# A change to a kernel

A Trainium2 kernel in raw Bass. Each change is traced through the code before it is run; then its result is given, and at the end why.

## The reference

~~~python
import numpy as np
import jax
import jax.numpy as jnp
def _softmax(x, axis=-1):
    return jax.nn.softmax(x, axis=axis)
def _gelu(x):
    return jax.nn.gelu(x, approximate=True)
def _silu(x):
    return jax.nn.silu(x)
def _sigmoid(x):
    return jax.nn.sigmoid(x)
def _layernorm(x, axis=-1, eps=1e-05):
    m = jnp.mean(x, axis=axis, keepdims=True)
    v = jnp.var(x, axis=axis, keepdims=True)
    return (x - m) / jnp.sqrt(v + eps)
def _scatter_add(tgt, idx, src, axis=0):
    return tgt.at[idx].add(src)
def _segment_sum(src, seg, n):
    return jax.ops.segment_sum(src, seg, n)
kernel_name = 'mk_conv_attn_hybrid_d2_conv_nchw512_r2_15d6fb'
def setup_inputs(seed: int=0):
    np.random.seed(seed)
    _w = jnp.asarray
    def _rec_inputs():
        import jax
        import jax.numpy as jnp
        _gk = jax.random.key(seed)
        x = 7.22e-05 + 1 * jax.random.normal(jax.random.fold_in(_gk, 1), (4, 256, 32, 32), jnp.float32)
        return x
    x = _rec_inputs()
    def _L0_conv_setup():
        import jax, jax.numpy as jnp
        import numpy as np
        B, C, H, W = (4, 256, 32, 32)
        RED = 8
        MID = C // RED
        key = jax.random.key(seed)
        ks = jax.random.split(key, 7)
        s = 0.02
        return {'x': jax.random.normal(ks[0], (B, C, H, W), dtype=jnp.float32), 'Wq': jax.random.normal(ks[1], (MID, C), dtype=jnp.float32) * s, 'bq': jnp.zeros((MID,), dtype=jnp.float32), 'Wk': jax.random.normal(ks[2], (MID, C), dtype=jnp.float32) * s, 'bk': jnp.zeros((MID,), dtype=jnp.float32), 'Wv': jax.random.normal(ks[3], (C, C), dtype=jnp.float32) * s, 'bv': jnp.zeros((C,), dtype=jnp.float32), 'alpha': jnp.ones((1,), dtype=jnp.float32)}
    _L0_conv_all = _L0_conv_setup()
    _L0_conv_in = {k: v for k, v in _L0_conv_all.items() if k in ('Wq', 'bq', 'Wk', 'bk', 'Wv', 'bv', 'alpha')}
    del _L0_conv_all
    def _L1_attn_setup():
        import jax, jax.numpy as jnp
        import numpy as np
        key = jax.random.key(seed)
        k1, k2 = jax.random.split(key)
        x = jax.random.normal(k1, (4, 1024, 256), dtype=jnp.float32)
        proxy = jax.random.normal(k2, (16, 256), dtype=jnp.float32)
        return {'x': x, 'proxy': proxy}
    _L1_attn_all = _L1_attn_setup()
    _L1_attn_in = {k: v for k, v in _L1_attn_all.items() if k in ('proxy',)}
    del _L1_attn_all
    def _L1_ffn_setup():
        import jax, jax.numpy as jnp
        import numpy as np
        E = 8
        TOP_K = 2
        H = 256
        DFF = 1024
        B, S = (4, 1024)
        key = jax.random.key(seed)
        k0, k1, k2, k3 = jax.random.split(key, 4)
        return {'hidden_states': jax.random.normal(k0, (B, S, H), jnp.float32), 'gate_w': jax.random.normal(k1, (E, H), jnp.float32) * 0.01, 'w1': jax.random.normal(k2, (E, H, DFF), jnp.float32) * (1.0 / np.sqrt(H)), 'b1': jnp.zeros((E, DFF), jnp.float32), 'w2': jax.random.normal(k3, (E, DFF, H), jnp.float32) * (1.0 / np.sqrt(DFF)), 'b2': jnp.zeros((E, H), jnp.float32)}
    _L1_ffn_all = _L1_ffn_setup()
    _L1_ffn_in = {k: v for k, v in _L1_ffn_all.items() if k in ('gate_w', 'w1', 'b1', 'w2', 'b2')}
    del _L1_ffn_all
    return {'x': x, 'L0_conv_Wq': _L0_conv_in['Wq'], 'L0_conv_bq': _L0_conv_in['bq'], 'L0_conv_Wk': _L0_conv_in['Wk'], 'L0_conv_bk': _L0_conv_in['bk'], 'L0_conv_Wv': _L0_conv_in['Wv'], 'L0_conv_bv': _L0_conv_in['bv'], 'L0_conv_alpha': _L0_conv_in['alpha'], 'L1_attn_proxy': _L1_attn_in['proxy'], 'L1_ffn_gate_w': _L1_ffn_in['gate_w'], 'L1_ffn_w1': _L1_ffn_in['w1'], 'L1_ffn_b1': _L1_ffn_in['b1'], 'L1_ffn_w2': _L1_ffn_in['w2'], 'L1_ffn_b2': _L1_ffn_in['b2']}
def reference(x, L0_conv_Wq, L0_conv_bq, L0_conv_Wk, L0_conv_bk, L0_conv_Wv, L0_conv_bv, L0_conv_alpha, L1_attn_proxy, L1_ffn_gate_w, L1_ffn_w1, L1_ffn_b1, L1_ffn_w2, L1_ffn_b2):
    import jax
    import jax.numpy as jnp
    def _L0_conv_ref(x, Wq, bq, Wk, bk, Wv, bv, alpha):
        import jax, jax.numpy as jnp
        import numpy as np
        B, C, H, W = (4, 256, 32, 32)
        RED = 8
        MID = C // RED
        b, c, h, w = x.shape
        n = h * w
        xf = x.reshape(b, c, n)
        q = jnp.einsum('mc,bcn->bmn', Wq, xf) + bq[None, :, None]
        k = jnp.einsum('mc,bcn->bmn', Wk, xf) + bk[None, :, None]
        v = jnp.einsum('oc,bcn->bon', Wv, xf) + bv[None, :, None]
        energy = jnp.einsum('bmi,bmj->bij', q, k)
        wmat = jax.nn.softmax(energy, axis=-1)
        y = jnp.einsum('bcj,bij->bci', v, wmat)
        y = y.reshape(b, c, h, w)
        return alpha[0] * y + x
    def _L1_attn_ref(x, proxy):
        import jax, jax.numpy as jnp
        import numpy as np
        num_proxies = proxy.shape[0]
        prods = jnp.einsum('pd,bsd->bps', proxy, x)
        y = jnp.cumsum(prods[..., None] * x[:, None, :, :], axis=2)
        w = jax.nn.softmax(prods / jnp.sqrt(jnp.float32(num_proxies)), axis=1)
        out = jnp.einsum('bps,bpsd->bsd', w, y)
        return out
    def _L1_ffn_ref(hidden_states, gate_w, w1, b1, w2, b2):
        import jax, jax.numpy as jnp
        import numpy as np
        E = 8
        TOP_K = 2
        H = 256
        DFF = 1024
        B, S = (4, 1024)
        b, s, h = hidden_states.shape
        flat = hidden_states.reshape(-1, h)
        logits = flat @ gate_w.T
        top_vals, top_idx = jax.lax.top_k(logits, TOP_K)
        top_w = jax.nn.softmax(top_vals, axis=-1)
        combine = jnp.sum(jax.nn.one_hot(top_idx, E, dtype=flat.dtype) * top_w[..., None], axis=1)
        out = jnp.zeros_like(flat)
        for e in range(E):
            hdn = jax.nn.gelu(flat @ w1[e] + b1[e])
            out = out + combine[:, e:e + 1] * (hdn @ w2[e] + b2[e])
        return out.reshape(b, s, h)
    def _gn(v, G=32, eps=1e-05):
        B_, C_, H_, W_ = v.shape
        g = v.reshape(B_, G, C_ // G, H_, W_)
        m = jnp.mean(g, axis=(2, 3, 4), keepdims=True)
        s = jnp.var(g, axis=(2, 3, 4), keepdims=True)
        return ((g - m) / jnp.sqrt(s + eps)).reshape(v.shape)
    def _ln_c(v, eps=1e-06):
        m = jnp.mean(v, axis=1, keepdims=True)
        s = jnp.var(v, axis=1, keepdims=True)
        return (v - m) / jnp.sqrt(s + eps)
    def _ln_t(v, eps=1e-05):
        m = jnp.mean(v, axis=-1, keepdims=True)
        s = jnp.var(v, axis=-1, keepdims=True)
        return (v - m) / jnp.sqrt(s + eps)
    def _to_tokens(v):
        B_, C_, H_, W_ = v.shape
        return v.reshape(B_, C_, H_ * W_).transpose(0, 2, 1)
    def _from_tokens(t, like):
        B_, C_, H_, W_ = like.shape
        return t.transpose(0, 2, 1).reshape(B_, C_, H_, W_)
    x = _L0_conv_ref(x, L0_conv_Wq, L0_conv_bq, L0_conv_Wk, L0_conv_bk, L0_conv_Wv, L0_conv_bv, L0_conv_alpha)
    t = _to_tokens(x)
    t = t + _L1_attn_ref(_ln_t(t), L1_attn_proxy)
    t = t + _L1_ffn_ref(_ln_t(t), L1_ffn_gate_w, L1_ffn_w1, L1_ffn_b1, L1_ffn_w2, L1_ffn_b2)
    x = _from_tokens(t, x)
    return x
_drawn_inputs = setup_inputs
def setup_inputs(seed=0):
    import zlib
    import numpy as np
    out = dict(_drawn_inputs(seed))
    spreads = {'L0_conv_bq': (0.0, 0.8),
     'L0_conv_bk': (0.0, 0.8),
     'L0_conv_bv': (0.0, 0.1),
     'L1_ffn_b1': (0.0, 0.8),
     'L1_ffn_b2': (0.0, 0.8)}
    factors = {'L1_ffn_gate_w': 8.0, 'L1_ffn_w1': 8.0, 'L1_ffn_w2': 8.0}
    for name, (base, spread) in spreads.items():
        noise = np.random.default_rng([zlib.crc32(name.encode()), seed]).standard_normal(out[name].shape)
        drawn = base * np.exp(spread * noise) if base else spread * noise
        out[name] = jnp.asarray(drawn.astype(out[name].dtype))
    for name, factor in factors.items():
        out[name] = (out[name] * factor).astype(out[name].dtype)
    return out
~~~

## The kernel

This version passes the check below. Parts that the changes do not touch are left out, as marked.

~~~python
from contextlib import ExitStack
import concourse.bass as bass
from concourse import mybir
from concourse.alu_op_type import AluOpType as ALU
F32 = mybir.dt.float32
F32R = mybir.dt.float32r
BF16 = mybir.dt.bfloat16
I32 = mybir.dt.int32
U32 = mybir.dt.uint32
ACT = mybir.ActivationFunctionType
AX = mybir.AxisListType
P = 128
B, C, N = 4, 256, 1024
KT = C // P
IT = N // P
NT = B * IT
TOK = B * N
MID = 32
HALF = 512
NP = 16
# ... lines 21 to 28 stand in the diff
LN_EPS = 1e-5
# ... lines 30 to 35 stand in the diff
def mm3(eng, out, lhs, rhs, first, last):
    (lh, ll), (rh, rl) = lhs, rhs
    eng.matmul(out, ll, rh, start=first, stop=False)
    eng.matmul(out, lh, rl, start=False, stop=False)
    return eng.matmul(out, lh, rh, start=False, stop=last)
class Fixed:
    def __init__(self, keep):
        self.proxy, self.gate = keep("proxy", [P, KT, NP]), keep("gate", [P, KT, E])
        self.causal = keep("causal", [P, P])
        self.before = keep("before", [P, P], BF16)
# ... lines 46 to 52 left out
class Norm:
    def __init__(self, keep, sem, name, fixed):
# ... lines 55 to 57 left out
        self.stat_d, self.mv_d, self.var_d, self.std_d, self.shift_d, self.done = (
            sem(name + "_" + n) for n in ("stats", "mean_var", "var", "inv_std", "shift", "applied"))
# ... lines 60 to 68 left out
    def scale_and_shift(self, pool, c):
# ... lines 70 to 73 left out
        pool.tensor_tensor(inv_std, self.mv[:, :, 1], self.fixed.eps[:, :], ALU.add).then_inc(self.var_d, 1)
# ... lines 75 to 77 left out
        pool.tensor_tensor(shift, shift, inv_std, ALU.mult).then_inc(self.shift_d, 1)
# ... lines 79 to 86 left out
def build(nc, x_ch, x_tok, wqk3, bqk3, wv_t, bv, alpha, proxy_t, gate_t, w1, b1_t, w2, b2, out):
    wsplit = nc.dram_tensor("wsplit", [E, P, WROW], F32, kind="Internal").ap()
    normed = nc.dram_tensor("normed", [TOK + P, C], F32, kind="Internal").ap()
    places = nc.dram_tensor("places", [SLOTS, 2], I32, kind="Internal").ap()
    with ExitStack() as outer:
        def sem(name):
            return outer.enter_context(nc.semaphore(name))
# ... lines 94 to 96 left out
        wbuf = keep("wbuf", [P, 2, WROW], F32R)
        ident = keep("ident", [P, P])
# ... lines 99 to 105 left out
        tabs = keep("tabs", [P, 6, TILES], I32)
        bias1, bias2 = keep("bias1", [P, E, FT]), keep("bias2", [P, E, C])
        stage_b(nc, sem, tok, ident, fixed, xn, norm1, record_out, tabs, bias1, bias2, normed, places, b1_t, b2, out)
        stage_c(nc, sem, wbuf, ident, tabs, bias1, bias2, wsplit, normed, places, out)
def stage_a(nc, sem, tok, wbuf, ident, fixed, xraw, xn, norm1, record_out, wsplit, normed, places, proxy_t, gate_t,
            x_ch, x_tok, wqk3, bqk3, wv_t, bv, alpha, w1, w2):
    with ExitStack() as ctx:
        def sb(name, shape, dt=F32):
            return ctx.enter_context(nc.sbuf_tensor(name, shape, dt))
# ... lines 115 to 134 left out
        wqk_in, consts, x_in, tok_in = sem("a_wqk_in"), sem("a_consts"), sem("a_x_in"), sem("a_tok_in")
        ident0, ident_ok, wsm_hi, wsm_ok = sem("a_ident0"), sem("a_ident"), sem("a_wsm_hi"), sem("a_wsm")
        x_hi, x_split = sem("a_x_hi"), sem("a_x_split")
        qk_mm, qk_full, qk_hi, qk_ok = sem("a_qk_mm"), sem("a_qk_full"), sem("a_qk_hi"), sem("a_qk_ok")
        v_mm, v_full, v_hi, v_ok = sem("a_v_mm"), sem("a_v_full"), sem("a_v_hi"), sem("a_v_ok")
        scored, maxed, exped = sem("a_scored"), sem("a_maxed"), sem("a_exped")
        turned, pt_hi, pt_ok = sem("a_turned"), sem("a_pt_hi"), sem("a_pt_ok")
        recip, scaled = sem("a_recip"), sem("a_scaled")
        summed, added = sem("a_summed"), sem("a_added")
        set0, norm_set, padding_ok = sem("a_set0"), sem("a_norm_set"), sem("a_padding")
        routing_in = sem("a_routing_in")
        w_in, w_hi, w_lo = [sem("a_w1_in"), sem("a_w2_in")], sem("a_w_hi"), sem("a_w_lo")
        w_out = [[sem(f"a_w{part + 1}_out{par}") for part in range(2)] for par in range(2)]
# ... lines 148 to 153 left out
        def _(sp):
# ... lines 155 to 160 left out
            sp.wait_ge(x_in, 16)
            sp.wait_ge(consts, 64)
            sp.dma_start(tok[:, :, :], x_tok.rearrange("(g p) c -> p g c", p=P)).then_inc(tok_in, 16)
            sp.dma_start(fixed.proxy[:, :, :], proxy_t.rearrange("(k p) n -> p k n", p=P)).then_inc(routing_in, 16)
            sp.dma_start(fixed.gate[:, :, :], gate_t.rearrange("(k p) n -> p k n", p=P)).then_inc(routing_in, 16)
            def load(e, part):
                src = (w1, w2)[part][bass.ds(e, 1)].rearrange("a (k p) f -> p (a k) f", p=P)
                dst = wraw[:, part].rearrange("p (k f) -> p k f", k=(KT, FT)[part])
# ... lines 169 to 175 stand in the diff
            with sp.Fori(0, E // 2 - 1) as h:
                for par in range(2):
                    for part in range(2):
                        wait_apart(sp, w_lo, done((h * 2 + par) * 2 + part))
                        load((h * 2 + (par + 3)) % E, part)
                        store(h * 2 + par, par, part)
# ... lines 182 to 189 stand in the diff
            pool.sem_inc(w_lo, CREDIT)
            for s in (v_ok, norm1.var_d, norm1.std_d, norm1.shift_d):
                pool.sem_inc(s, CREDIT)
            for s in w_out[0] + w_out[1]:
                pool.sem_inc(s, 16)
            pool.memset(ident[:, :], 0.0).then_inc(ident0, 1)
            pool.wait_ge(ident0, 1)
            pool.affine_select(out=ident[:, :], in_=ident[:, :], compare_op=ALU.not_equal, fill=1.0,
                               base=0, pattern=[[-1, P]], channel_multiplier=1).then_inc(ident_ok, 1)
            pool.memset(fixed.causal[:, :], 1.0).then_inc(set0, 1)
            pool.memset(fixed.before[:, :], 1.0).then_inc(set0, 1)
# ... lines 201 to 224 left out
            pool.dma_start(normed[TOK:TOK + P, :], zero_row[:, :]).then_inc(record_out[1], 16)
            def image(b, more):
                for ch in range(4):
                    pool.wait_ge(v_hi, done(b * 4 + ch))
                    pool.tensor_tensor(vl[:, 2 * ch:2 * ch + 2, :], vf[:, ch % 2].rearrange("p (j c) -> p j c", j=2),
                                       vh[:, 2 * ch:2 * ch + 2, :].bitcast(F32), ALU.subtract).then_inc(v_ok, 1)
                for par in range(2):
                    for part in range(2):
                        if more and (par, part) == (0, 1):
                            pool.wait_ge(x_hi, b + 3)
                            pool.tensor_tensor(xl[:, :, :], xraw[:, :, :], xh[:, :, :].bitcast(F32),
                                               ALU.subtract).then_inc(x_split, 1)
                        pool.wait_ge(w_hi, (b * 4 + (par * 2 + part + 1)) * 2)
                        at, n = part * W2AT, W2AT // 2
                        pool.tensor_tensor(wbuf[:, par, at + n:at + 2 * n], wraw[:, part],
                                           wbuf[:, par, at:at + n].bitcast(F32), ALU.subtract).then_inc(w_lo, 1)
# ... lines 241 to 247 left out
        def _(act):
# ... lines 249 to 253 left out
            def whole_qk(b, kind):
                act.wait_ge(qk_mm, done(b * 2 + kind))
                act.wait_ge(turned, done(b * IT - 2 + kind))
                act.activation(qkf[:, kind], (ps_sc, ps_pt[0])[kind][0:3 * MID, :], ACT.Identity,
                               bias=bqk[:, kind:kind + 1]).then_inc(qk_full, 1)
            def image(b, more):
# ... lines 260 to 275 left out
                def weights_high(it):
                    par, part, half = it // 4, it // 2 % 2, it % 2
# ... lines 278 to 280 left out
                    at, n = part * W2AT, W2AT // 4
# ... lines 282 to 322 left out
        def _(dve):
# ... lines 324 to 336 left out
            def stack(b, kind):
# ... lines 338 to 341 left out
                at = slice(MID, 2 * MID) if kind == 0 else slice(2 * MID, 3 * MID)
# ... lines 343 to 394 left out
        def _(pe):
# ... lines 396 to 399 left out
            def project_qk(b, kind):
# ... lines 401 to 406 left out
                for n in range(N // HALF):
                    cols = slice(n * HALF, (n + 1) * HALF)
# ... lines 409 to 412 left out
            def image(b, more):
                pe.wait_ge(pt_ok, done(b * IT - 1))
                def project_v(ch):
# ... lines 416 to 418 left out
                    for j in range(2):
                        rows = slice((2 * ch + j) * P, (2 * ch + j + 1) * P)
# ... lines 421 to 424 left out
                def score(it):
# ... lines 426 to 429 left out
                    for n in range(N // HALF):
                        cols = slice(n * HALF, (n + 1) * HALF)
# ... lines 432 to 470 left out
def stage_b(nc, sem, tok, ident, fixed, xn, norm1, record_out, tabs, bias1, bias2, normed, places, b1_t, b2, out):
    with ExitStack() as ctx:
        def sb(name, shape, dt=F32):
            return ctx.enter_context(nc.sbuf_tensor(name, shape, dt))
        def ps(name, shape):
            return ctx.enter_context(nc.psum_tensor(name, shape, F32))
# ... lines 477 to 499 left out
        count_i, tiles_i = sb("count_i", [P, E], I32), sb("tiles_i", [P, E], I32)
        n_tiles, ends = sb("n_tiles", [P, E]), sb("ends", [P, E])
        past, picked = sb("past", [P, TILES, E]), sb("picked", [P, TILES, E])
        passed, starts, first = sb("passed", [P, TILES]), sb("starts", [P, TILES]), sb("first", [P, TILES])
        expert, expert_i = sb("expert", [P, TILES]), sb("expert_i", [P, TILES], I32)
# ... lines 505 to 512 left out
        ps_count = ps_small[:, 0:E]
# ... lines 514 to 531 left out
        def steps(eng, body):
            for i in range(-2, 1):
                body(i, i % 2)
            with eng.Fori(0, CH // 2 - 2) as k:
                for j in range(2):
                    body(k * 2 + (1 + j), 1 - j)
            for i in range(CH - 3, CH + 1):
                body(i, i % 2)
# ... lines 540 to 543 left out
        def _(sp):
# ... lines 545 to 547 left out
            def body(i, par):
# ... lines 549 to 561 left out
        def _(pool):
            for s in (norm2.var_d, norm2.std_d, norm2.shift_d):
                pool.sem_inc(s, CREDIT)
            def scatter(c, par):
                wait_apart(pool, record_d, done(c))
                for k, b in [(k, b) for k in range(2) for b in range(B)]:
                    pool.indirect_dma_start(
                        out=places, out_offset=bass.IndirectOffsetOnAxis(ap=place[:, par, k, b:b + 1], axis=0),
                        in_=record[:, par, k, b, :], in_offset=None).then_inc(record_out[par], 16)
            def body(i, par):
# ... lines 572 to 584 left out
        def _(act):
# ... lines 586 to 595 left out
            def body(i, par):
# ... lines 597 to 623 left out
        def _(dve):
# ... lines 625 to 671 left out
            def mark(c):
# ... lines 673 to 675 left out
                for k in range(2):
                    last = dve.tensor_tensor(hot[:, k], fixed.expert_id[:, :].unsqueeze(1).to_broadcast([P, B, E]),
# ... lines 678 to 682 left out
                dve.tensor_tensor(chose[:, :, :], hot[:, 0], hot[:, 1], ALU.add).then_inc(chose_d, 1)
            def find_places(c, par):
                dve.wait_ge(rank_mm, done(c))
                dve.tensor_tensor(rank[:, :, :], ps_rank.rearrange("p (b e) -> p b e", b=B),
                                  fixed.place0[:, :].unsqueeze(1).to_broadcast([P, B, E]), ALU.add).then_inc(rank_d, 1)
                dve.wait_ge(rank_d, done(c))
                for k in range(2):
                    last = dve.tensor_tensor(hot_rank[:, k], hot[:, k], rank[:, :, :], ALU.mult)
                last.then_inc(hotrank_d, 1)
                dve.tensor_reduce(newly[:, :], chose[:, :, :].rearrange("p b e -> p e b"), AX.X, ALU.add).then_inc(newly_d, 1)
                dve.wait_ge(newly_d, done(c))
                dve.tensor_tensor(counts_m[:, :], counts_m[:, :], newly[:, :], ALU.add).then_inc(count_d, 1)
                dve.wait_ge(gexp_d, done(c))
                dve.tensor_scalar(gap_den[:, :], gap_exp[:, :], 1.0, None, ALU.add).then_inc(den_d, 1)
                dve.wait_ge(hotrank_d, done(c))
                dve.tensor_reduce(place_f[:, :, :], hot_rank[:, :, :, :], AX.X, ALU.add).then_inc(placef_d, 1)
# ... lines 699 to 707 left out
                dve.wait_ge(place_d, c * 2 + (CREDIT + 2))
                dve.tensor_scalar(fixed.token_id[:, :], fixed.token_id[:, :], float(P), None, ALU.add).then_inc(tokid_d, 1)
                dve.tensor_tensor(record[:, par, 1, :, 1].bitcast(F32), gap_exp[:, :], record[:, par, 0, :, 1].bitcast(F32),
                                  ALU.mult).then_inc(record_d, 1)
                dve.wait_ge(tokid_d, done(c))
            def body(i, par):
# ... lines 714 to 732 left out
            def make_table():
                n = 0
                def then(instruction):
                    nonlocal n
                    n += 1
                    instruction.then_inc(table_step, 1)
                    dve.wait_ge(table_step, n)
# ... lines 740 to 747 stand in the diff
                then(dve.tensor_tensor(past[:, :, :], fixed.tile_id[:, :].unsqueeze(2).to_broadcast([P, TILES, E]),
                                       per_tile(ends[:, :]), ALU.is_ge))
                then(dve.tensor_reduce(passed[:, :], past[:, :, :], AX.X, ALU.add))
# ... lines 751 to 757 stand in the diff
                dve.tensor_scalar(tabs[:, T_NEXT, :], expert[:, :], 1.0, float(E - 1), ALU.add, ALU.min)
                dve.memset(tabs[:, T_FIRST, 0:1], 0)
                dve.tensor_tensor(first[:, 1:TILES], expert[:, 1:TILES], expert[:, 0:TILES - 1], ALU.is_gt)
                then(dve.tensor_copy(expert_i[:, :], expert[:, :]))
                dve.tensor_scalar(tabs[:, T_BUFFER, :], expert_i[:, :], 1, None, ALU.bitwise_and)
                then(dve.scalar_tensor_tensor(out=tabs[:, T_FIRST, 1:TILES], in0=expert[:, 1:TILES], scalar=float(E - 1),
                                              in1=first[:, 1:TILES], op0=ALU.is_lt, op1=ALU.mult))
# ... lines 765 to 768 left out
        def _(pe):
            for s in (t1_mm, prod_mm, pw_mm, a_mm, state_mm, out_mm, t2_mm, logit_mm, rank_mm):
                pe.sem_inc(s, CREDIT)
# ... lines 772 to 803 left out
            def turn_products(c, par):
                pe.wait_ge(pw_d, done(c))
                pe.wait_ge(state_d, done(c - 1))
                for j, src in enumerate((prod[:, par], prod_w)):
                    for b in range(B):
                        at = (j * B + b) * P
# ... lines 810 to 823 left out
            def body(i, par):
# ... lines 825 to 856 left out
            pe.matmul(ps_count, fixed.ones[:, :], counts_m[:, :], start=True, stop=True).then_inc(counted, 1)
T_EXPERT, T_PLACE, T_FIRST, T_NEXT, T_BUFFER, T_TOTAL = range(6)
def stage_c(nc, sem, wbuf, ident, tabs, bias1, bias2, wsplit, normed, places, out):
    with ExitStack() as ctx:
        def sb(name, shape, dt=F32):
            return ctx.enter_context(nc.sbuf_tensor(name, shape, dt))
# ... lines 863 to 889 stand in the diff
                start = lo + SLOT
                loops = (hi - 1 - AHEAD - start) // SLOT
                for u in range(lo, start):
                    body(u, u % SLOT)
                with eng.Fori(0, loops) as k:
                    for i in range(SLOT):
                        body(k * SLOT + (start + i), (start + i) % SLOT)
                u = start + loops * SLOT
            for u in range(u, end + 1):
                body(u, u % SLOT)
        def within(u, lo, hi):
            return not isinstance(u, int) or lo <= u < hi
        def all_tiles(eng, run):
            run(0, USUAL)
            with eng.If(entry(eng, T_TOTAL, 0, TILES) > USUAL):
                run(USUAL, TILES)
        def later(u, step):
            return not isinstance(u, int) or u >= step
        def entry(eng, row, u, top):
            return eng.value_load(tabs[0:1, row, bass.ds(u, 1)], min_val=0, max_val=top)
        def before(u, slot):
            return u // SLOT if isinstance(u, int) else (u - slot) // SLOT
        block = ctx.enter_context(nc.Block())
# ... lines 913 to 946 stand in the diff
                    sp.wait_ge(record_in, (TILES - AHEAD) * 16)
            all_tiles(sp, run)
        @block.gpsimd
        def _(pool):
            for s in (from_d, to_d):
# ... lines 952 to 1117 stand in the diff
           L1_attn_proxy, L1_ffn_gate_w, L1_ffn_w1, L1_ffn_b1, L1_ffn_w2, L1_ffn_b2):
    import numpy as np
    import concourse.bacc as bacc
    from concourse.bass_utils import run_bass_kernel_spmd
    flat = np.asarray(x).reshape(B, C, N)
    wq, wk, wv = (np.asarray(w) for w in (L0_conv_Wq, L0_conv_Wk, L0_conv_Wv))
    laid = {
# ... lines 1125 to 1148 left out
~~~

## The check

Each version is built for the chip and then run in the instruction-level simulator with its race detector on. The run must end, and the outputs must be finite and agree with the reference within bounds. A version can fail by a data race, a semaphore race, a deadlock, NaN or inf, wrong values, a read of memory that it has not written, or a refusal by the build. The simulator fills memory that was never written with NaN and refuses most reads of bytes that still belong to an earlier tile.

## Change 1, to the kernel above

~~~diff
--- before.py
+++ after.py
@@ -21,8 +21,10 @@
 E, F = 8, 1024
 FT = F // P
 CAP = TOK
-TILES = 2 * TOK // P + E - 1
-USUAL = 2 * TOK // P + E // 2
+PAIR = 2 * P
+TILES = 2 * TOK // PAIR + E - 1
+USUAL = 2 * TOK // PAIR + E // 2
+QUARTERS = 4
 SLOTS = -(-(E * CAP + E * P) // (P * P)) * P * P
 WROW = 2 * KT * F + 2 * FT * C
 W2AT = 2 * KT * F
@@ -30,6 +32,8 @@
 CREDIT = 2
 def done(i):
     return i + (CREDIT + 1)
+def quarter(u, q):
+    return u * QUARTERS + (q + 1 + QUARTERS)
 def wait_apart(eng, sem, value):
     eng.wait_ge(sem, value)
     eng.nop(nofuse=True)
@@ -169,7 +173,7 @@
                 sp.dma_start(dst, src).then_inc(w_in[part], 16)
             def store(i, par, part):
                 at = slice(part * W2AT, (part + 1) * W2AT)
-                sp.dma_start(wsplit[bass.ds(i + 2, 1)].rearrange("a p w -> (a p) w")[:, at],
+                sp.dma_start(wsplit[bass.ds((i + 2) % E, 1)].rearrange("a p w -> (a p) w")[:, at],
                              wbuf[:, par, at].bitcast(F32)).then_inc(w_out[par][part], 16)
             load(2, 0)
             load(2, 1)
@@ -182,8 +186,12 @@
             for part in range(2):
                 wait_apart(sp, w_lo, done((E - 2) * 2 + part))
                 load(1, part)
-            for s in w_out[0] + w_out[1]:
-                sp.wait_ge(s, 16 * (E // 2))
+            store(E - 2, 0, 0)
+            wait_apart(sp, w_lo, done((E - 1) * 2))
+            store(E - 1, 1, 0)
+            for par in range(2):
+                sp.wait_ge(w_out[par][0], 16 * (E // 2 + 1))
+                sp.wait_ge(w_out[par][1], 16 * (E // 2))
             sp.wait_ge(routing_in, 32)
         @block.gpsimd
         def _(pool):
@@ -740,8 +748,8 @@
                 def per_tile(x):
                     return x.unsqueeze(1).to_broadcast([P, TILES, E])
                 dve.wait_ge(counted, 1)
-                then(dve.tensor_scalar(count_i[:, :], ps_count, float(P - 1), None, ALU.add))
-                then(dve.tensor_scalar(tiles_i[:, :], count_i[:, :], P.bit_length() - 1, None, ALU.arith_shift_right))
+                then(dve.tensor_scalar(count_i[:, :], ps_count, float(PAIR - 1), None, ALU.add))
+                then(dve.tensor_scalar(tiles_i[:, :], count_i[:, :], PAIR.bit_length() - 1, None, ALU.arith_shift_right))
                 then(dve.tensor_scalar(n_tiles[:, :], tiles_i[:, :], 1.0, None, ALU.max))
                 then(dve.tensor_tensor_scan(ends[:, :], fixed.ones[:, 0:E], n_tiles[:, :], 0.0, ALU.mult, ALU.add))
                 dve.tensor_copy(tabs[:, T_TOTAL, 0:1], ends[:, E - 1:E])
@@ -751,7 +759,7 @@
                 then(dve.tensor_tensor(picked[:, :, :], past[:, :, :], per_tile(n_tiles[:, :]), ALU.mult))
                 then(dve.tensor_reduce(starts[:, :], picked[:, :, :], AX.X, ALU.add))
                 then(dve.tensor_tensor(starts[:, :], fixed.tile_id[:, :], starts[:, :], ALU.subtract))
-                then(dve.scalar_tensor_tensor(out=tabs[:, T_PLACE, :], in0=passed[:, :], scalar=float(CAP // P),
+                then(dve.scalar_tensor_tensor(out=tabs[:, T_PLACE, :], in0=passed[:, :], scalar=float(CAP // PAIR),
                                               in1=starts[:, :], op0=ALU.mult, op1=ALU.add))
                 then(dve.tensor_scalar(expert[:, :], passed[:, :], float(E - 1), None, ALU.min))
                 dve.tensor_copy(tabs[:, T_EXPERT, :], expert[:, :])
@@ -863,27 +871,24 @@
         def ps(name, shape):
             return ctx.enter_context(nc.psum_tensor(name, shape, F32))
         SLOT = 4
-        records = sb("records", [P, TILES, 2], I32)
-        from_row, to_row = sb("from_row", [P, SLOT], I32), sb("to_row", [P, 2], I32)
-        x = sb("x_rows", [P, SLOT, C])
-        xth, xtl = sb("xth", [P, 2, KT, P], F32R), sb("xtl", [P, 2, KT, P], F32R)
-        h = sb("h", [P, F])
-        hb = sb("hb", [P, FT, P])
-        g = sb("g", [P, FT, P])
-        gh, gl = sb("gh", [P, 2, FT, P], F32R), sb("gl", [P, 2, FT, P], F32R)
-        yb, y = sb("yb", [P, C]), sb("y", [P, 2, C])
-        ps_x = ps("ps_x", [P, KT * P])
-        ps_h = ps("ps_h", [P, F])
-        ps_ht = ps("ps_ht", [P, F])
+        records = sb("records", [P, TILES, 2, 2], I32)
+        from_row, to_row = sb("from_row", [P, SLOT, 2], I32), sb("to_row", [P, 2], I32)
+        x = sb("x_rows", [P, SLOT, 2, C])
+        xth, xtl = sb("xth", [P, KT, PAIR], F32R), sb("xtl", [P, KT, PAIR], F32R)
+        g = sb("g", [P, FT, PAIR])
+        gh, gl = sb("gh", [P, FT, PAIR], F32R), sb("gl", [P, FT, PAIR], F32R)
+        yb, y = sb("yb", [P, 2, C]), sb("y", [P, 2, C])
+        ps_x = ps("ps_x", [P, KT, PAIR])
+        ps_h = ps("ps_h", [P, FT, PAIR])
         ps_y = [ps(f"ps_y{i}", [P, HALF]) for i in range(2)]
         opening_records, first_records, record_in = sem("c_opening_records"), sem("c_first_records"), sem("c_record_in")
         w_in = [sem("c_w1_in"), sem("c_w2_in")]
         x_in = [sem(f"c_x_in{i}") for i in range(SLOT)]
         y_out, from_d, to_d = sem("c_y_out"), sem("c_from_row"), sem("c_to_row")
-        xt_mm, h_mm, ht_mm, y_mm = sem("c_xt_mm"), sem("c_h_mm"), sem("c_ht_mm"), sem("c_y_mm")
-        xh_d, h_d, g_d = sem("c_x_high"), sem("c_h"), sem("c_g")
-        xl_d, hb_d, gh_d, gl_d, yb_d, y_d = (sem("c_" + n) for n in ("x_low", "hb", "g_high", "g_low", "yb", "y"))
-        AHEAD, LEAD = 8, 5
+        xt_mm, h_mm, y_mm = sem("c_xt_mm"), sem("c_h_mm"), sem("c_y_mm")
+        xh_d, g_d = sem("c_x_high"), sem("c_g")
+        xl_d, gh_d, gl_d, yb_d, y_d = (sem("c_" + n) for n in ("x_low", "g_high", "g_low", "yb", "y"))
+        AHEAD, LEAD = 6, 3
         def steps(eng, body, lo, hi, end):
             u = lo
             if hi == USUAL:
@@ -913,34 +918,38 @@
         @block.sync
         def _(sp):
             def load_record(u, loaded):
-                at = entry(sp, T_PLACE, u, SLOTS // P - 1)
-                sp.dma_start(records[:, bass.ds(u, 1), :].rearrange("p a r -> p (a r)"),
-                             places.rearrange("(t p) r -> t p r", p=P)[bass.ds(at, 1)].rearrange("a p r -> (a p) r")
-                             ).then_inc(loaded, 16)
-            def load_weights(part, expert, buffer, cond=None):
-                at = slice(part * W2AT, (part + 1) * W2AT)
-                sp.dma_start(wbuf[:, bass.ds(buffer, 1), at].rearrange("p a w -> p (a w)").bitcast(F32),
-                             wsplit[bass.ds(expert, 1)].rearrange("a p w -> (a p) w")[:, at],
-                             **({} if cond is None else {"cond": cond})).then_inc(w_in[part], 16)
+                at = entry(sp, T_PLACE, u, SLOTS // PAIR - 1)
+                sp.dma_start(records[:, bass.ds(u, 1), :, :].rearrange("p a h r -> p (a h) r"),
+                             places.rearrange("(t h p) r -> t p h r", h=2, p=P)[bass.ds(at, 1)].rearrange(
+                                 "a p h r -> (a p) h r")).then_inc(loaded, 16)
+            def load_w1(u, par):
+                expert = entry(sp, T_EXPERT, u, E - 1)
+                wait_apart(sp, h_mm, quarter(u - 2, QUARTERS - 1))
+                if later(u, 2):
+                    wait_apart(sp, w_in[0], (u - 1) * 16)
+                sp.dma_start(wbuf[:, par, 0:W2AT].bitcast(F32),
+                             wsplit[bass.ds(expert, 1)].rearrange("a p w -> (a p) w")[:, 0:W2AT]).then_inc(w_in[0], 16)
+            def load_w2(u):
+                first = entry(sp, T_FIRST, u, 1)
+                nxt = entry(sp, T_NEXT, u, E - 1)
+                buffer = entry(sp, T_BUFFER, u, 1)
+                wait_apart(sp, y_mm, done(u - 1))
+                if later(u, 1):
+                    wait_apart(sp, w_in[1], u * 16)
+                sp.dma_start(wbuf[:, bass.ds(1 - buffer, 1), W2AT:].rearrange("p a w -> p (a w)").bitcast(F32),
+                             wsplit[bass.ds(nxt, 1)].rearrange("a p w -> (a p) w")[:, W2AT:], cond=first).then_inc(w_in[1], 16)
             for u in range(AHEAD):
-                load_record(u, opening_records if u < 2 else first_records)
+                load_record(u, opening_records if u < 1 else first_records)
             def run(lo, hi):
                 def body(u, slot):
                     if lo == 0 and within(u + AHEAD, AHEAD, TILES):
                         if later(u, 1):
                             wait_apart(sp, record_in, u * 16)
                         load_record(u + AHEAD, record_in)
-                    for part, used in enumerate((h_mm, y_mm)):
-                        t = u - 2 * part
-                        if within(t, max(lo - 1, 0), hi - 1):
-                            first = entry(sp, T_FIRST, t, 1)
-                            nxt = entry(sp, T_NEXT, t, E - 1)
-                            buffer = entry(sp, T_BUFFER, t, 1)
-                            wait_apart(sp, used, done(t - 1))
-                            if later(t, 1):
-                                wait_apart(sp, w_in[part], t * 16)
-                            load_weights(part, nxt, 1 - buffer, cond=first)
-                steps(sp, body, max(lo - 1, 0), hi, hi)
+                    if within(u, max(lo - 1, 0), hi - 1):
+                        load_w1(u + 1, (slot + 1) % 2)
+                        load_w2(u)
+                steps(sp, body, max(lo - 1, 0), hi, hi - 2)
                 for part in range(2):
                     sp.wait_ge(w_in[part], (hi - 1) * 16)
                 if lo == 0:
@@ -952,166 +961,165 @@
                 pool.sem_inc(s, CREDIT)
             def gather(u, slot):
                 if later(u, SLOT):
-                    wait_apart(pool, x_in[slot], before(u, slot) * 16)
+                    wait_apart(pool, x_in[slot], before(u, slot) * 32)
                 if later(u, AHEAD):
                     wait_apart(pool, record_in, (u - (AHEAD - 1)) * 16)
-                pool.tensor_copy(from_row[:, slot:slot + 1], records[:, bass.ds(u, 1), 0]).then_inc(from_d, 1)
+                pool.tensor_copy(from_row[:, slot], records[:, bass.ds(u, 1), :, 0].rearrange("p a h -> p (a h)")
+                                 ).then_inc(from_d, 1)
                 if later(u, SLOT):
                     wait_apart(pool, xt_mm, done(u - SLOT))
                 wait_apart(pool, from_d, done(u))
-                pool.indirect_dma_start(out=x[:, slot, :], out_offset=None, in_=normed,
-                                        in_offset=bass.IndirectOffsetOnAxis(ap=from_row[:, slot:slot + 1], axis=0)
-                                        ).then_inc(x_in[slot], 16)
-            def scatter(u, par):
+                for half in range(2):
+                    pool.indirect_dma_start(out=x[:, slot, half, :], out_offset=None, in_=normed,
+                                            in_offset=bass.IndirectOffsetOnAxis(ap=from_row[:, slot, half:half + 1], axis=0)
+                                            ).then_inc(x_in[slot], 16)
+            def scatter_half(u, half):
+                wait_apart(pool, y_d, u * 2 + (half + 1 + CREDIT))
+                pool.indirect_dma_start(out=out, out_offset=bass.IndirectOffsetOnAxis(ap=to_row[:, half:half + 1], axis=0),
+                                        in_=y[:, half, :], in_offset=None, compute_op=ALU.add).then_inc(y_out, 16)
+            def scatter_first(u):
                 if later(u, 1):
-                    wait_apart(pool, y_out, u * 16)
-                pool.tensor_copy(to_row[:, par:par + 1], records[:, bass.ds(u, 1), 0]).then_inc(to_d, 1)
-                wait_apart(pool, y_d, done(u))
+                    wait_apart(pool, y_out, u * 32)
+                pool.tensor_copy(to_row[:, :], records[:, bass.ds(u, 1), :, 0].rearrange("p a h -> p (a h)")).then_inc(to_d, 1)
                 wait_apart(pool, to_d, done(u))
-                pool.indirect_dma_start(out=out, out_offset=bass.IndirectOffsetOnAxis(ap=to_row[:, par:par + 1], axis=0),
-                                        in_=y[:, par, :], in_offset=None, compute_op=ALU.add).then_inc(y_out, 16)
+                scatter_half(u, 0)
+            def scatter_second(u):
+                wait_apart(pool, y_out, u * 32 + 16)
+                scatter_half(u, 1)
             def run(lo, hi):
                 def body(u, slot):
+                    if within(u - 1, lo, hi):
+                        scatter_first(u - 1)
                     if within(u + LEAD, lo, hi):
                         gather(u + LEAD, (slot + LEAD) % SLOT)
-                    if within(u - 2, lo, hi):
-                        scatter(u - 2, slot % 2)
+                    if within(u - 1, lo, hi):
+                        scatter_second(u - 1)
                 for u in range(lo, min(lo + LEAD, hi)):
-                    if u == 2:
-                        wait_apart(pool, first_records, (AHEAD - 2) * 16)
+                    if u == 1:
+                        wait_apart(pool, first_records, (AHEAD - 1) * 16)
                     gather(u, u % SLOT)
-                steps(pool, body, lo, hi, hi + 1)
-                pool.wait_ge(y_out, hi * 16)
-            pool.wait_ge(opening_records, 32)
+                steps(pool, body, lo, hi, hi)
+                pool.wait_ge(y_out, hi * 32)
+            pool.wait_ge(opening_records, 16)
             all_tiles(pool, run)
         @block.scalar
         def _(act):
-            for s in (xh_d, h_d, g_d):
-                act.sem_inc(s, CREDIT)
-            def x_high(u, par):
+            act.sem_inc(xh_d, CREDIT)
+            act.sem_inc(g_d, QUARTERS)
+            def x_high(u):
                 act.wait_ge(xt_mm, done(u))
-                act.wait_ge(h_mm, done(u - 2))
-                act.activation(xth[:, par], ps_x[:, :].rearrange("p (k t) -> p k t", k=KT), ACT.Copy).then_inc(xh_d, 1)
+                act.wait_ge(h_mm, quarter(u - 1, QUARTERS - 1))
+                act.activation(xth[:, :, :], ps_x[:, :, :], ACT.Copy).then_inc(xh_d, 1)
+            def gelu(u):
+                e = entry(act, T_EXPERT, u, E - 1)
+                for q in range(QUARTERS):
+                    act.wait_ge(h_mm, quarter(u, q))
+                    act.wait_ge(gl_d, quarter(u - 1, q))
+                    for f in (2 * q, 2 * q + 1):
+                        last = act.activation(g[:, f, :], ps_h[:, f, :], ACT.Gelu_apprx_tanh,
+                                              bias=bias1[:, bass.ds(e, 1), f:f + 1].rearrange("p a f -> p (a f)"))
+                    last.then_inc(g_d, 1)
             def run(lo, hi):
                 def body(u, slot):
-                    par = slot % 2
-                    if within(u, lo, hi):
-                        act.wait_ge(h_mm, done(u))
-                        act.wait_ge(ht_mm, done(u - 1))
-                        act.activation(h[:, :], ps_h[:, :], ACT.Copy).then_inc(h_d, 1)
-                    if within(u + 2, lo, hi):
-                        x_high(u + 2, par)
-                    if within(u, lo, hi):
-                        act.wait_ge(hb_d, done(u))
-                        act.wait_ge(gl_d, done(u - 1))
-                        act.activation(g[:, :, :], hb[:, :, :], ACT.Gelu_apprx_tanh).then_inc(g_d, 1)
-                x_high(lo, lo % 2)
-                x_high(lo + 1, (lo + 1) % 2)
+                    gelu(u)
+                    if within(u + 1, lo, hi):
+                        x_high(u + 1)
+                x_high(lo)
                 steps(act, body, lo, hi, hi - 1)
             all_tiles(act, run)
         @block.vector
         def _(dve):
-            for s in (xl_d, hb_d, gh_d, gl_d, yb_d, y_d):
+            for s in (xl_d, yb_d, y_d):
                 dve.sem_inc(s, CREDIT)
-            def x_low(u, par):
+            for s in (gh_d, gl_d):
+                dve.sem_inc(s, QUARTERS)
+            def x_low(u):
                 dve.wait_ge(xh_d, done(u))
-                dve.tensor_tensor(xtl[:, par], ps_x[:, :].rearrange("p (k t) -> p k t", k=KT), xth[:, par].bitcast(F32),
-                                  ALU.subtract).then_inc(xl_d, 1)
-            def result(u, par):
+                dve.tensor_tensor(xtl[:, :, :], ps_x[:, :, :], xth[:, :, :].bitcast(F32), ALU.subtract).then_inc(xl_d, 1)
+            def result(u):
                 e = entry(dve, T_EXPERT, u, E - 1)
                 dve.wait_ge(y_mm, done(u))
-                dve.wait_ge(y_d, done(u - 1))
-                dve.tensor_tensor(yb[:, :], ps_y[par][:, 0:C], bias2[:, bass.ds(e, 1), :].rearrange("p a c -> p (a c)"),
-                                  ALU.add).then_inc(yb_d, 1)
-                if later(u, 2):
-                    dve.wait_ge(y_out, (u - 1) * 16)
-                dve.wait_ge(yb_d, done(u))
-                share = records[:, bass.ds(u, 1), 1].bitcast(F32)
-                dve.tensor_scalar(y[:, par, :], yb[:, :], share, None, ALU.mult).then_inc(y_d, 1)
+                dve.wait_ge(y_d, u * 2 + CREDIT)
+                for half in range(2):
+                    dve.tensor_tensor(yb[:, half], ps_y[half][:, 0:C], bias2[:, bass.ds(e, 1), :].rearrange("p a c -> p (a c)"),
+                                      ALU.add).then_inc(yb_d, 1)
+                for half in range(2):
+                    if later(u, 1):
+                        dve.wait_ge(y_out, (u - 1) * 32 + (half + 1) * 16)
+                    dve.wait_ge(yb_d, u * 2 + (half + 1 + CREDIT))
+                    share = records[:, bass.ds(u, 1), half, 1].bitcast(F32)
+                    dve.tensor_scalar(y[:, half, :], yb[:, half], share, None, ALU.mult).then_inc(y_d, 1)
+            def split_g(u):
+                dve.wait_ge(y_mm, done(u - 1))
+                for q in range(QUARTERS):
+                    fs = slice(2 * q, 2 * q + 2)
+                    dve.wait_ge(g_d, quarter(u, q))
+                    dve.tensor_copy(gh[:, fs], g[:, fs]).then_inc(gh_d, 1)
+                    dve.wait_ge(gh_d, quarter(u, q))
+                    dve.tensor_tensor(gl[:, fs], g[:, fs], gh[:, fs].bitcast(F32), ALU.subtract).then_inc(gl_d, 1)
             def run(lo, hi):
                 def body(u, slot):
-                    par = slot % 2
-                    if within(u - 2, lo, hi):
-                        result(u - 2, par)
+                    if within(u - 1, lo, hi):
+                        result(u - 1)
                     if within(u, lo, hi):
-                        e = entry(dve, T_EXPERT, u, E - 1)
-                        dve.wait_ge(ht_mm, done(u))
-                        dve.wait_ge(g_d, done(u - 1))
-                        bias = bias1[:, bass.ds(e, 1), :].rearrange("p a f -> p (a f)").unsqueeze(2).to_broadcast([P, FT, P])
-                        dve.tensor_tensor(hb[:, :, :], ps_ht[:, :].rearrange("p (f t) -> p f t", f=FT), bias,
-                                          ALU.add).then_inc(hb_d, 1)
-                    if within(u + 2, lo, hi):
-                        x_low(u + 2, par)
-                    if within(u, lo, hi):
-                        dve.wait_ge(g_d, done(u))
-                        dve.wait_ge(y_mm, done(u - 2))
-                        dve.tensor_copy(gh[:, par], g[:, :, :]).then_inc(gh_d, 1)
-                        dve.wait_ge(gh_d, done(u))
-                        dve.tensor_tensor(gl[:, par], g[:, :, :], gh[:, par].bitcast(F32), ALU.subtract).then_inc(gl_d, 1)
-                x_low(lo, lo % 2)
-                x_low(lo + 1, (lo + 1) % 2)
+                        split_g(u)
+                    if within(u + 1, lo, hi):
+                        x_low(u + 1)
+                x_low(lo)
                 if lo == 0:
-                    dve.wait_ge(opening_records, 32)
-                    dve.wait_ge(first_records, (AHEAD - 2) * 16)
-                steps(dve, body, lo, hi, hi + 1)
+                    dve.wait_ge(opening_records, 16)
+                    dve.wait_ge(first_records, (AHEAD - 1) * 16)
+                steps(dve, body, lo, hi, hi)
             all_tiles(dve, run)
         @block.tensor
         def _(pe):
-            for s in (xt_mm, h_mm, ht_mm, y_mm):
+            for s in (xt_mm, y_mm):
                 pe.sem_inc(s, CREDIT)
+            pe.sem_inc(h_mm, QUARTERS)
             def turn_x(u, slot):
-                pe.wait_ge(x_in[slot], (before(u, slot) + 1) * 16)
+                pe.wait_ge(x_in[slot], (before(u, slot) + 1) * 32)
                 pe.wait_ge(xl_d, done(u - 1))
-                for k in range(KT):
-                    last = pe.transpose(ps_x[:, k * P:(k + 1) * P], x[:, slot, k * P:(k + 1) * P], ident[:, :])
+                for half in range(2):
+                    for k in range(KT):
+                        last = pe.transpose(ps_x[:, k, half * P:(half + 1) * P], x[:, slot, half, k * P:(k + 1) * P], ident[:, :])
                 last.then_inc(xt_mm, 1)
-            def weights(u, part):
-                buffer = entry(pe, T_BUFFER, u, 1)
-                both = wbuf[:, bass.ds(buffer, 1), part * W2AT:(part + 1) * W2AT].rearrange("p a w -> p (a w)")
-                rows = (KT, FT)[part]
+            def high_and_low(both, rows):
                 return [both[:, i * W2AT // 2:(i + 1) * W2AT // 2].rearrange("p (k n) -> p k n", k=rows) for i in range(2)]
             def layer1(u, par):
-                wh, wl = weights(u, 0)
+                wh, wl = high_and_low(wbuf[:, par, 0:W2AT], KT)
                 if later(u, 1):
                     pe.wait_ge(w_in[0], u * 16)
                 pe.wait_ge(xl_d, done(u))
-                pe.wait_ge(h_d, done(u - 1))
-                for n in range(F // HALF):
-                    cols = slice(n * HALF, (n + 1) * HALF)
-                    for k in range(KT):
-                        last = mm3(pe, ps_h[:, cols], (xth[:, par, k], xtl[:, par, k]), (wh[:, k, cols], wl[:, k, cols]),
-                                   k == 0, k == KT - 1)
-                last.then_inc(h_mm, 1)
-            def turn_h(u):
-                pe.wait_ge(h_d, done(u))
-                pe.wait_ge(hb_d, done(u - 1))
-                for f in range(FT):
-                    last = pe.transpose(ps_ht[:, f * P:(f + 1) * P], h[:, f * P:(f + 1) * P], ident[:, :])
-                last.then_inc(ht_mm, 1)
-            def layer2(u, par):
-                wh, wl = weights(u, 1)
+                for q in range(QUARTERS):
+                    pe.wait_ge(g_d, quarter(u - 1, q))
+                    for f in (2 * q, 2 * q + 1):
+                        cols = slice(f * P, (f + 1) * P)
+                        for k in range(KT):
+                            last = mm3(pe, ps_h[:, f, :], (wh[:, k, cols], wl[:, k, cols]), (xth[:, k], xtl[:, k]),
+                                       k == 0, k == KT - 1)
+                    last.then_inc(h_mm, 1)
+            def layer2(u):
+                buffer = entry(pe, T_BUFFER, u, 1)
+                wh, wl = high_and_low(wbuf[:, bass.ds(buffer, 1), W2AT:].rearrange("p a w -> p (a w)"), FT)
                 if later(u, 1):
                     pe.wait_ge(w_in[1], u * 16)
-                pe.wait_ge(gl_d, done(u))
-                pe.wait_ge(yb_d, done(u - 2))
+                pe.wait_ge(yb_d, u * 2 + CREDIT)
                 for f in range(FT):
-                    last = mm3(pe, ps_y[par][:, 0:C], (gh[:, par, f], gl[:, par, f]), (wh[:, f], wl[:, f]),
-                               f == 0, f == FT - 1)
+                    if f % 2 == 0:
+                        pe.wait_ge(gl_d, quarter(u, f // 2))
+                    for half in range(2):
+                        rows = slice(half * P, (half + 1) * P)
+                        last = mm3(pe, ps_y[half][:, 0:C], (gh[:, f, rows], gl[:, f, rows]), (wh[:, f], wl[:, f]),
+                                   f == 0, f == FT - 1)
                 last.then_inc(y_mm, 1)
             def run(lo, hi):
                 def body(u, slot):
-                    par = slot % 2
-                    if within(u, lo, hi):
-                        layer1(u, par)
-                    if within(u - 2, lo, hi):
-                        layer2(u - 2, par)
-                    if within(u, lo, hi):
-                        turn_h(u)
-                    if within(u + 2, lo, hi):
-                        turn_x(u + 2, (slot + 2) % SLOT)
+                    layer1(u, slot % 2)
+                    if within(u + 1, lo, hi):
+                        turn_x(u + 1, (slot + 1) % SLOT)
+                    layer2(u)
                 turn_x(lo, lo % SLOT)
-                turn_x(lo + 1, (lo + 1) % SLOT)
-                steps(pe, body, lo, hi, hi + 1)
+                steps(pe, body, lo, hi, hi - 1)
             all_tiles(pe, run)
 INPUTS = ["x_ch", "x_tok", "wqk3", "bqk3", "wv_t", "bv", "alpha", "proxy_t", "gate_t", "w1", "b1_t", "w2", "b2"]
 def kernel(x, L0_conv_Wq, L0_conv_bq, L0_conv_Wk, L0_conv_bk, L0_conv_Wv, L0_conv_bv, L0_conv_alpha,
~~~

### Trace

1. The hunks in order.
- Constants: `PAIR = 256`, `TILES = 8192//256 + 7 = 39`, `USUAL = 32 + 4 = 36`, `QUARTERS = 4`.
- `quarter(u, q) = 4u + q + 5`.
- Stage A `store`: the row becomes `(i + 2) % E`. After the loop, `store(E-2, 0, 0)` and `store(E-1, 1, 0)` are added, with new `w_out` totals.
- `make_table`: rounding by PAIR and place scale `CAP // PAIR = 16`.
- Stage C buffers: `records`, `from_row`, `x`, `xth`, `xtl`, `g`, `gh`, `gl`, `yb`, `y`, `ps_x`, `ps_h`, `ps_y`; AHEAD 6, LEAD 3.
- SP: `load_w1` runs per tile into `wbuf[:, par]`, `load_w2` is conditional.
- Pool, ACT, DVE and PE bodies are rewritten for pairs and quarters.

2. PSUM. `ps_x` is 2·256·4 = 2048 bytes, one bank. `ps_h` is 8·256·4 = 8192 bytes, four banks, two f per bank. `ps_y` takes two banks. Total is seven of eight.
Is a quarter one bank? f = 2q and 2q+1 fill bank q, so ACT reads bank q while PE writes another bank. Within a bank, group f=2q closes before 2q+1 opens. The second `start` clears bits only, and group 2q is finished, so its data stays.
In `ps_x` four transposes share a bank and accumulate nothing.

3. Stage C SBUF. Old bytes: records 39+32=71 tiles·8=568, x 4096, xth and xtl 4096, h+hb+g 12288, gh+gl 16384, yb+y 3072, about 40.5 KiB.
New bytes: 39·16=624, x 8192, xth+xtl 4096, g 8192, gh+gl 16384, yb+y 4096, about 41.6 KiB. `tabs` and the table buffers shrink with TILES. Growth is small.

4. Table. Per-expert region is CAP = 4096 places = 16 pairs of 256. SLOTS = ceil((32768+1024)/16384)·16384 = 49152, so SLOTS//PAIR = 192.
Largest T_PLACE: passed can be 8 for surplus tiles, giving 8·16 + start offset. With minimum totals (32 pairs) offset is at most 6, so 134 < 192. The row holds 134·256+255 = 34559, under 49152.
Are padding places prefilled? Initialisation lines are left out; the unchanged SLOTS suggests whole-array fill in P·P blocks. A pair's half-filled tail lies inside its own region or, for a zero-count expert, at region start; a full expert has exactly 16 pairs. Places past 8·4096 need the fill over all SLOTS, and 134 pairs exceed E·CAP+E·P = 33792 = 132 pairs.
Can place 134 be reached? Tiles beyond T_TOTAL within USUAL: total is at least 32, so surplus index 35 gives offset 3, place 131. Indices 36 to 38 are record-loaded but not run. At total 32 they reach 134, still under SLOTS.

5. Number of tiles. Sum of ceil(c/256) is at most 32+7 = 39 with zero-count experts counted as one. It fits.

6. Stage A weight stores. In the loop h=0..2, i = 0..5, rows 2..7. After it, E-2=6 maps to row 0 and E-1=7 to row 1, part 0 only.
Why no part 1? `load_w2` reads row T_NEXT, always at least 1. Part 1 of expert 0 stays in `wbuf` buffer 0 and expert 1 in buffer 1, as the passing code had for both parts.
Does stage C read row 1 of W2? `load_w2(u)` has cond=first and nxt = min(expert+1, 7). T_FIRST is 1 only at a tile whose expert exceeds the preceding one, and 0 at tile 0, so nxt is 2 or more. Rows 2..7 are written.

7. Expert 0 W1 store: is `w_lo` reached? Before it `wait_apart(w_lo, done(12))`, then `done(13)` for part 1. i=6, par 0, part 0 is increment 13, value 2+13=15=done(12). Then `done(14)`=17 is i=7, part 0. Both high and low halves are covered because Pool's low waits for `w_hi`.
`store(6,0,0)` reads `wbuf[:,0,0:W2AT]`; nothing overwrites it in stage A. Final waits: par p part 0 had credit 16 plus three loop stores 48 plus one = 80 = 16·5. Part 1: 64 = 16·4. Both exact.
Last image's uses of `w_out` credits sit on the unchanged high/low writers: i=6 waits for stores of i=4, presumably exact thresholds; the new increment on `w_out[0][0]` follows i=6's completion. Thus no wait is met by it early.
`done(15)`, W2 of expert 1, is waited nowhere on SP, as before; the stage edge orders it through the block end.

8. `load_w1(u+1, par)`. SP body at u=0 issues tile 1 into par 1 with wait `h_mm >= quarter(-1,3) = 4`, the credit. It reads row expert(1), which is 0 or 1, both stored. Tile 0 uses buffer 0, expert 0, already there.
u=1: loads tile 2 into par 0, waits `h_mm >= quarter(0,3)=8`: tile 0's four quarters. `w_in[0] >= 16`. PE `layer1(1)` waits 16, `layer1(2)` 32. SP waits for load u-1 before issuing the next, so a wait meets only one load's increments. Last: u=34 loads tile 35 in par 1; matches slot 35%4=3, par 1.
End: `w_in[0] >= (hi-1)·16 = 560`, 35 loads. Second run: u from 35 loads 36, waits quarter(34,3). `later(36,2)` gives 35·16 = 560. Good.

9. `load_w2(u)`, u=0: buffer T_BUFFER(0)=0, first=0, skipped transfer still counts, as before. u: target 1-buffer(u) held the previous expert; last used by tile u-1, `y_mm >= done(u-1)`. `w_in[1]` spacing u·16. PE `layer2(u)` needs loads up to u-1: u·16.
Cycle check on SP: body u waits `h_mm` of tile u-1 for load_w1(u+1), then y_mm of u-1. PE order: layer1(u), turn_x(u+1), layer2(u). layer1(u+1) needs load issued in body u, whose earlier load_w2(u-1) waits y_mm(u-2). No cycle.

10. `steps` bounds. Its partly unchanged loop uses `hi - 1 - AHEAD`. For lo=0, hi=36: start=4, loops=(36-1-6-4)//4=6, dynamic u 4..27, tail 28..end. SP record load in the loop reaches u+6 = 33 < 39. In the tail, u up to 34 while TILES-AHEAD = 33 loads are needed: u=0..32, all issued, `record_in >= 33·16`.
SP lo is max(0-1,0)=0, end 34. Second run: lo=35, end=37, which issues tiles 36..38. The `hi == USUAL` branch is skipped.
PE end=hi-1=35, with `layer1` unconditional; the dynamic u never exceeds 27.
Pool u+LEAD in the loop is at most 30.

11. Records. opening: tile 0 only, 16. first: tiles 1..5, 80 = (6-1)·16. Pool gathers 0, then waits at u=1, and gathers 1 and 2. Gather u≥6 waits `record_in >= (u-5)·16`: u=6 needs 16. SP waits `u*16` before each. Good. Dynamic body u=4 gathers 7: symbolic u+3 with `later` true; `u=4+3`: SLOT and AHEAD both hold.
Records DMA: destination `p (a h) r` partition first, source `(a p) h r` partition first; shapes 128×2×2.

12. Gather slots. x_in[slot] gets 32 per tile. Gather u≥4 waits `before·32`: u=4 32. turn_x(u) waits (before+1)·32. For tile 4, 64. Both halves in flight share a semaphore, but the wait is for their full sum.
`from_row[slot]` reuse: the wait on x_in precedes. xt_mm done(u-4) covers x.
`tensor_copy` of `[P,2]` matches.

13. Scatter. to_row rewrite waits `y_out >= u·32`. y_d per half: half 0 is 2u+3, half 1 2u+4; seed 2. Second half waits `y_out >= 32u+16`, so accumulates are serial. DVE rewriting y[half] for u waits (u-1)·32+16(half+1): scatter of tile u-1's half. Correct.
Pool order at body u: scatter_first(u-1), gather(u+3), scatter_second(u-1). gather(u+3) waits xt_mm done(u-1), already done. DVE result(u-1) half 1 does not depend on gather. No cycle.
`yb` rewrite waits `y_d >= 2u+2`, both prior scalings. `ps_y` rewrite waits `yb_d >= 2u+2`, both prior adds. Good.

14. ACT and DVE. `gelu(u)` q: h_mm quarter(u,q), gl_d quarter(u-1,q) frees g. DVE split_g: y_mm done(u-1) frees gh, gl; gh_d then gl_d per quarter. g_d after second activation; ACT completes in FIFO order per the Trainium skill's PSUM page. PE `layer1` q waits g_d quarter(u-1,q) before bank q.
x_high(u+1) waits h_mm quarter(u,3), xt_mm: turn_x(u+1) follows layer1(u). It rewrites xth while xtl rewritten only after xh_d. DVE x_low(u+1) writes xtl, last read by layer1(u): ordered through xh_d. turn_x(u+1) overwrites ps_x after xl_d done(u), which layer1(u) waited.

15. DVE body order: result(u-1), split_g(u), x_low(u+1). PE layer2(u) needs yb_d of u-1 and gl_d of u; both precede. layer1(u+1) needs x_low(u+1), not layer2(u). result(u-1) half 0 needs Pool scatter of u-2, done by body u-1. No circular wait.
Race subtlety: `split_g(u)` writes gh; earlier DVE gl reads are in y_mm's chain. ACT g[q] reuse after gl_d covers gh's read too, because gl waited gh_d.

16. Layer 1 operands: lhs is weights [128, 128], rhs xth[:, k] [128, 256], out [128, 256] at F on partitions; bias per partition `b1_t`. bias1 is [P, E, FT], matching the activation's per-partition bias with f. `mm3` keeps both fp32r. Layer 2 out is [tokens, C]. Bias read at a register offset reduces to [P,1]. Legal.

17. The riskiest new access is the per-tile overwrite of `wbuf[:, par, 0:W2AT]`, closed by `wait_apart(sp, h_mm, quarter(u - 2, QUARTERS - 1))`. Next is the row-0/row-1 read, closed by the two new stores and `w_out` totals of 80. The place fill past 132 pairs rests on left-out lines. The forecast is a pass.

Verdict before the run: it passes the check (chance of passing: 79 in 100).

### Result

The version passed the check. It also gave the right result on a Trainium2 chip.

## Why change 1 passed

A near version produced NaN or inf:

~~~text
NonfiniteError: wsplit has 524288 nan elements, 100%
~~~

From that version to this one:

~~~diff
--- before.py
+++ after.py
@@ -174,5 +174,5 @@
             def store(i, par, part):
                 at = slice(part * W2AT, (part + 1) * W2AT)
-                sp.dma_start(wsplit[bass.ds(i + 2, 1)].rearrange("a p w -> (a p) w")[:, at],
+                sp.dma_start(wsplit[bass.ds((i + 2) % E, 1)].rearrange("a p w -> (a p) w")[:, at],
                              wbuf[:, par, at].bitcast(F32)).then_inc(w_out[par][part], 16)
             load(2, 0)
@@ -187,6 +187,10 @@
                 wait_apart(sp, w_lo, done((E - 2) * 2 + part))
                 load(1, part)
-            for s in w_out[0] + w_out[1]:
-                sp.wait_ge(s, 16 * (E // 2))
+            store(E - 2, 0, 0)
+            wait_apart(sp, w_lo, done((E - 1) * 2))
+            store(E - 1, 1, 0)
+            for par in range(2):
+                sp.wait_ge(w_out[par][0], 16 * (E // 2 + 1))
+                sp.wait_ge(w_out[par][1], 16 * (E // 2))
             sp.wait_ge(routing_in, 32)
         @block.gpsimd
~~~

The easiest place to break was `load_w1`. It fetches W1 for each next tile by `expert = entry(sp, T_EXPERT, u, E - 1)`, so rows 0 and 1 of `wsplit` are now read. In the old kernel those experts stayed in `wbuf`, and the loads used only T_NEXT on a first tile, which is at least 2, so those rows needed no data.

Stage A's loop stores i = 0..5 into rows 2..7. The lines that keep the change right are `store(E - 2, 0, 0)`, then `wait_apart(sp, w_lo, done((E - 1) * 2))` and `store(E - 1, 1, 0)`. With `(i + 2) % E` they fill rows 0 and 1. The wait on `w_out[par][0]` for 16·5 = 80 holds stage A open until both land.

The near version lacks exactly these lines. Its message names 524288 NaN elements of `wsplit`, 100%. That is 128·4096, one expert's W1 part (W2AT = 4096), read unwritten. The row is likely 0, read for tile 1 when expert 0 has a second tile; the message does not name it. The rule, that unwritten memory is NaN, comes from the check's description. Part 1 of those rows needs no store: `load_w2` transfers only where T_FIRST is 1, and T_NEXT is then at least 2.

The trace in hindsight. The forecast was right. Steps 6 to 8 decided it: stores to rows 0 and 1, the `w_out` totals 80 and 64, and the reads by T_EXPERT.

Step 3 is false in "about 40.5 KiB" and "about 41.6 KiB": its own terms sum to 40504 and 41584 bytes, which are 39.6 and 40.6 KiB. Step 14 is false in "ACT completes in FIFO order per the Trainium skill's PSUM page": that page says the ScalarE queue is strict FIFO, not that completion is.

Step 4 guessed the place fill ("suggests whole-array fill"), step 7 the writers' thresholds ("presumably exact thresholds"), and step 9 that "skipped transfer still counts"; their lines or rules are not printed. The passing run met no fault in them.

To carry over. When a change reloads from DRAM data that used to stay resident on chip, list every row and part that the new index can reach, and match each to a store and to a wait for its full completion count.
